# A change to a kernel

A Trainium2 kernel in Tile. Each change is traced through the code before it is run; then its result is given, and at the end why.

## The inputs

From the reference program:

~~~python
kernel_name = 'mk_adj_preln_d2_adj_512_3f3451'
def setup_inputs(seed: int = 0):
    np.random.seed(seed)
    _w = jnp.asarray
    def _rec_inputs():
        import jax
        import jax.numpy as jnp
        _gk = jax.random.key(seed)
        x = -0.0002928 + 1 * jax.random.normal(jax.random.fold_in(_gk, 1), (32, 512, 512), jnp.float32)
        _a = jax.random.bernoulli(jax.random.fold_in(_gk, 2), 0.0078125, (512, 512))
        _af = _a.astype(jnp.float32)
        adj = _af
        return x, adj
    x, adj = _rec_inputs()
    def _L0_gnn_setup():
        import jax, jax.numpy as jnp
        import numpy as np
        B, N, D, H = (4, 2048, 512, 8)
        HD = D // H
        key = jax.random.key(seed)
        ks = jax.random.split(key, 10)
        x = jax.random.normal(ks[0], (B, N, D), dtype=jnp.float32)
        adj = (jax.random.uniform(ks[1], (N, N)) < 0.1).astype(jnp.float32)
        s = 1.0 / np.sqrt(D)
        Wq = jax.random.normal(ks[2], (D, D), dtype=jnp.float32) * s
        Wk = jax.random.normal(ks[3], (D, D), dtype=jnp.float32) * s
        Wv = jax.random.normal(ks[4], (D, D), dtype=jnp.float32) * s
        Wo = jax.random.normal(ks[5], (D, D), dtype=jnp.float32) * s
        bq = jnp.zeros((D,), jnp.float32)
        bk = jnp.zeros((D,), jnp.float32)
        bv = jnp.zeros((D,), jnp.float32)
        bo = jnp.zeros((D,), jnp.float32)
        return {'x': x, 'adj': adj, 'Wq': Wq, 'bq': bq, 'Wk': Wk, 'bk': bk, 'Wv': Wv, 'bv': bv, 'Wo': Wo, 'bo': bo}
    _L0_gnn_all = _L0_gnn_setup()
    _L0_gnn_in = {k: v for k, v in _L0_gnn_all.items() if k in ('Wq', 'bq', 'Wk', 'bk', 'Wv', 'bv', 'Wo', 'bo', )}
    del _L0_gnn_all
    def _L1_gnn_setup():
        import jax, jax.numpy as jnp
        import numpy as np
        ALPHA = 0.2
        key = jax.random.key(seed)
        k0, k1, k2, k3 = jax.random.split(key, 4)
        B, N, C, F = (64, 1024, 512, 512)
        x = jax.random.normal(k0, (B, N, C), dtype=jnp.float32)
        W = jax.random.normal(k1, (C, F), dtype=jnp.float32) * (1.414 / np.sqrt(C + F))
        a = jax.random.normal(k2, (2 * F, 1), dtype=jnp.float32) * (1.414 / np.sqrt(2 * F + 1))
        beta = jnp.ones((1,), dtype=jnp.float32)
        mask = (jax.random.uniform(k3, (N, N)) < 0.3).astype(jnp.float32)
        return {'x': x, 'W': W, 'a': a, 'beta': beta, 'mask': mask}
    _L1_gnn_all = _L1_gnn_setup()
    _L1_gnn_in = {k: v for k, v in _L1_gnn_all.items() if k in ('W', 'a', 'beta', )}
    del _L1_gnn_all
    return {
        "x": x,
        "adj": adj,
        "L0_gnn_Wq": _L0_gnn_in["Wq"],
        "L0_gnn_bq": _L0_gnn_in["bq"],
        "L0_gnn_Wk": _L0_gnn_in["Wk"],
        "L0_gnn_bk": _L0_gnn_in["bk"],
        "L0_gnn_Wv": _L0_gnn_in["Wv"],
        "L0_gnn_bv": _L0_gnn_in["bv"],
        "L0_gnn_Wo": _L0_gnn_in["Wo"],
        "L0_gnn_bo": _L0_gnn_in["bo"],
        "L1_gnn_W": _L1_gnn_in["W"],
        "L1_gnn_a": _L1_gnn_in["a"],
        "L1_gnn_beta": _L1_gnn_in["beta"],
    }
~~~

## The kernel

This version passes the check below. Parts that the changes do not touch are left out, as marked.

~~~python
from contextlib import ExitStack
import concourse.bass as bass
import concourse.tile as tile
from concourse import mybir
from concourse.bass import ts
from concourse.masks import make_identity
from concourse._compat import with_exitstack
F32 = mybir.dt.float32
BF16 = mybir.dt.bfloat16
I32 = mybir.dt.int32
U8 = mybir.dt.uint8
AF = mybir.ActivationFunctionType
ALU = mybir.AluOpType
AX = mybir.AxisListType
BY_HAND = {
    mybir.EngineType.PE, mybir.EngineType.DVE, mybir.EngineType.Pool, mybir.EngineType.Activation,
}
P = 128
HD = 64
NEG = -1e9
EPS = 1e-5
ALPHA = 0.2
VS = 2.0 ** 60
RMAX = 2.0 ** 60
H = 256
A11, A12, NA22, S1, S2, S3, S4 = range(7)
GAP = (13.0, 26.0, 14.0, 24.0)
GAPS = {0: (14.0, 1.0, 4.0, 24.0), 1: (12.0, 12.0, 2.0, 14.0)}
LAST_GAPS = (3.0, 14.0, 12.0, 3.0)
def product(nc, out, lhsT, rhs, start=True, stop=True, onto=False):
    for s in range(0, out.shape[0], HD):
        nc.tensor.matmul(
            out[s : s + HD], lhsT[:, s : s + HD], rhs, start=start, stop=stop, skip_group_check=onto
        )
def bcast_rows(ap, n):
    return bass.AP(tensor=ap.tensor, offset=ap.offset, ap=[[0, P], [1, n]])
# ... lines 37 to 54 left out
):
    nc = tc.nc
    B, N, D = x.shape
    T = N // P
    C = D // P
    NP = D // P
    const = ctx.enter_context(tc.tile_pool(name="const", bufs=1))
    def ctile(shape, name, dt=F32):
        return const.tile(shape, dt, name=name, tag=name)
    wq, wk, wv, wo, w1 = (ctile([P, 7, 2, H], n) for n in ("wq", "wk", "wv", "wo", "w1"))
# ... lines 65 to 89 left out
    dram = ctx.enter_context(tc.tile_pool(name="dram", bufs=2, space=bass.MemoryType.DRAM))
    def as_row(dst, col, name, mix=False):
        d = dram.tile([N], F32, name=f"row_{name}", tag="row")
        if mix:
            nc.sync.dma_start(d.rearrange("(p t) -> p t", t=T), col)
        else:
            nc.sync.dma_start(d.rearrange("(t p) -> p t", p=P), col, allow_slow_non_contiguous=True)
        nc.sync.dma_start(dst, d.unsqueeze(0).to_broadcast([P, N]))
    def mixed(ap):
        return ap.rearrange("p (q t) -> p t q", t=T)
# ... lines 100 to 102 left out
    work = fast.enter_context(tc.tile_pool(name="work", bufs=2))
    psum = fast.enter_context(tc.tile_pool(name="psum", bufs=1, space=bass.MemoryType.PSUM))
    def wtile(shape, name, tag, bufs, dt=F32):
        return work.tile(shape, dt, name=name, tag=tag, bufs=bufs)
    clock = {"pe": 0.0, "dve": 0.0}
    at_ends = [True]
    spare, ends = [], []
    def run_spare(i):
        _, ready, cost, fn, _ = spare.pop(i)
        clock["dve"] = max(clock["dve"], ready) + cost
        fn()
    def pe(us):
        clock["pe"] += us
        till = clock["pe"] + (1.0 if at_ends[0] else 0.4)
        while True:
            due = [i for i, (_, t, _) in enumerate(ends) if t <= till]
            fits = [
                (by, i) for i, (_, t, cost, _, by) in enumerate(spare)
                if max(clock["dve"], t) + cost <= till
            ]
            if due:
                ends.pop(due[0])[2]()
            elif fits:
                run_spare(min(fits)[1])
            else:
                return
    def dve(us):
        clock["dve"] = max(clock["dve"], clock["pe"]) + us
    def later(key, wait, by, cost, fn):
        now = max(clock["dve"], clock["pe"])
        spare.append((key, now + wait, cost, fn, now + by))
    def then(key, fn, wait=0.0):
        ends.append((key, clock["dve"] + wait, fn))
    def need(key):
        waits = at_ends[0] and key not in ("e", "es") and any(e[0] == key for e in spare + ends)
        run_all(key)
        if waits:
            clock["pe"] = max(clock["pe"], clock["dve"])
    def run_all(key):
        while True:
            mine = [i for i, e in enumerate(ends) if e[0] == key]
            todo = [i for i, e in enumerate(spare) if e[0] == key]
            if mine:
                ends.pop(mine[0])[2]()
            elif todo:
                run_spare(todo[0])
            else:
                return
    adj_sb = []
    adj_b = wtile([P, T, N], "adj_b", "oP", 3, BF16)
    def load_adj():
        for t in range(T):
            r = wtile([P, N], f"adj_{t}", "at", 4)
            nc.sync.dma_start(r, adj[ts(t, P), :])
            adj_sb.append(r)
    def turn_adj(k):
        p = psum.tile([P, N], F32, name=f"pa_{k}", tag=("po", "pd", "s")[k % 3])
        for t in range(T):
            nc.tensor.transpose(p[:, ts(t, P)], adj_sb[t][:, ts(k, P)], ident)
        nc.scalar.copy(adj_b[:, k, :], p)
        pe(0.5)
    def edges():
        one = wtile([P, P], "one", "rd", 1, BF16)
        nc.vector.memset(one, 1.0)
        p = psum.tile([P, N], F32, name="pe8", tag="pd")
        for k in range(T):
            nc.tensor.matmul(p, one, adj_b[:, k, :], start=k == 0, stop=k == T - 1)
        nc.vector.tensor_scalar(edge8, p, 0.0, HD ** -0.5, op0=ALU.not_equal, op1=ALU.mult)
    def masks():
        def mask(k):
            nc.vector.scalar_tensor_tensor(
                maskT[:, k, :], edge8, HD ** 0.5, adj_b[:, k, :], op0=ALU.mult, op1=ALU.subtract
            )
        def keep(k):
            nc.vector.tensor_copy(mixed(adjT[:, k, :]), adj_b[:, k, :].rearrange("p (t q) -> p t q", t=T))
        def other(t):
            sq = wtile([P, N], f"sq_{t}", "y", 3)
            nc.vector.scalar_tensor_tensor(sq, adj_sb[t], -1.0, adj_sb[t], op0=ALU.add, op1=ALU.mult)
            nc.vector.tensor_reduce(
                bad[:, t : t + 1], sq, axis=AX.X, op=ALU.max, apply_absolute_value=True
            )
        for k in range(T):
            mask(k)
            dve(0.75)
            later("bad", 40.0, 200.0, 0.75, lambda k=k: keep(k))
        for t in range(T):
            later("bad", 60.0, 200.0, 1.35, lambda t=t: other(t))
    def load_blocks(w, ap, name, queue):
        a21 = wtile([P, 2, H], f"a21_{name}", "hn", 4)
        for dst, r, c in ((w[:, A11], 0, 0), (w[:, NA22], 1, 1), (a21, 0, 1), (w[:, A12], 1, 0)):
            queue.dma_start(dst, ap[ts(r, H), ts(c, H)].rearrange("(c p) f -> p c f", p=P))
        return a21
    def combine(eng, w, a21, scale=None):
        if scale is not None:
            for t in (w[:, A11], w[:, A12], w[:, NA22], a21):
                eng.tensor_scalar(t, t, scale, 1.0, op0=ALU.mult, op1=ALU.mult)
        combine_first(eng, w, a21)
        combine_rest(eng, w, a21)
    def combine_first(eng, w, a21):
        eng.tensor_tensor(w[:, S1], a21, w[:, NA22], op=ALU.add)
    def combine_rest(eng, w, a21):
        eng.tensor_tensor(w[:, S2], w[:, S1], w[:, A11], op=ALU.subtract)
        eng.tensor_tensor(w[:, S3], w[:, A11], a21, op=ALU.subtract)
        eng.tensor_tensor(w[:, S4], w[:, A12], w[:, S2], op=ALU.subtract)
        eng.tensor_scalar(w[:, NA22], w[:, NA22], -1.0, 1.0, op0=ALU.mult, op1=ALU.mult)
    def value_row(a21, bvr):
        p = psum.tile([P, D], F32, name="pc", tag="x")
        for c in range(C):
            for o, blocks in enumerate(((wo[:, A11], wo[:, A12]), (a21, wo[:, NA22]))):
                product(
                    nc, p[:, ts(o, H)], bvr[:, c, :], blocks[c // 2][:, c % 2, :],
                    start=c == 0 and o == 0, stop=c == C - 1 and o == 1,
                )
        nc.vector.tensor_add(c_row, c_row, p)
        combine(nc.gpsimd, wo, a21)
    def row_constants():
        wa2 = wtile([P, 2, C, 2], "wa2", "wa2", 1)
        wa = wtile([P, 2, C], "wa", "wa", 1)
        def dot(g, c, o, ar):
            blocks = ((w1[:, A11], w1[:, A12]), (aw, w1[:, NA22]))
            scr = wtile([P, H], f"scr_{g}_{c}_{o}", "y", 3)
            nc.vector.tensor_tensor_reduce(
                scr, blocks[o][c // 2][:, c % 2, :], ar[:, ts(o, H)], 1.0, 0.0,
                op0=ALU.mult, op1=ALU.add, accum_out=wa2[:, g, c, o : o + 1],
            )
            if c == C - 1 and o == 1:
                nc.vector.tensor_tensor(wa[:, g, :], wa2[:, g, :, 0], wa2[:, g, :, 1], op=ALU.add)
                as_row((wa1_r, wa2_r)[g], wa[:, g, :], f"wa{g}")
                if g == 1:
                    combine(nc.gpsimd, w1, aw)
        for g in range(2):
            ar = wtile([P, D], f"a_{g}", ("s1", "as")[g], 1)
            nc.sync.dma_start(ar, bass.AP(tensor=a.tensor, offset=a.offset + g * D, ap=[[0, P], [1, D]]))
            for c in range(C):
                for o in range(2):
                    later("wa", 40.0, 75.0, 0.5, lambda g=g, c=c, o=o, ar=ar: dot(g, c, o, ar))
    def stats(src, name, mv):
        st = wtile([P, 6], f"st_{name}", "st", 4)
        nc.vector.bn_stats(st, src)
        nc.vector.bn_aggr(mv, st)
    def root(rstd, mv):
        nc.vector.tensor_scalar_add(rstd, mv[:, :, 1], EPS)
        nc.gpsimd.tensor_tensor(rstd, rstd, mhalf[:, : rstd.shape[1]], op=ALU.pow)
    def load(b):
        xs = []
        for t in range(T):
            r = wtile([P, D], f"x_{b}_{t}", "x", 4)
            (nc.scalar if b == 0 and t % 2 else nc.sync).dma_start(r, x[b, ts(t, P), :])
            xs.append(r)
        return xs
    def norm0(b, xs, wait=30.0, more=10.0):
        mv = wtile([P, T, 2], f"mv0_{b}", "mv0", 2)
        rstd = wtile([P, T], f"rs0_{b}", "rs0", 2)
        def first(t):
            stats(xs[t], f"a{b}_{t}", mv[:, t, :])
            n = T if b else 2
            if (t + 1) % n == 0:
                root(rstd[:, t + 1 - n : t + 1], mv[:, t + 1 - n : t + 1, :])
                for u in range(t + 1 - n, t + 1):
                    later(("x", b), more, more + 5.0, 0.55, lambda u=u: second(u))
        def second(t):
            nc.vector.tensor_scalar(
                xs[t], xs[t], mv[:, t, 0:1], rstd[:, t : t + 1], op0=ALU.subtract, op1=ALU.mult
            )
        for t in range(T):
            later(("x", b), wait, wait + 20.0, 0.95, lambda t=t: first(t))
    def pair(b, name, p, tag, bufs):
        return wtile([P, 2, N], f"{name}_{b}_{p}", tag, bufs)
    def block(pairs, k):
        i, j = divmod(k, 2)
        return pairs[i][:, :, ts(j, H)]
    def combos(b, name, pairs):
        b11, b12, b21, b22 = (block(pairs, k) for k in range(4))
        t2, t3 = (wtile([P, 2, H], f"{name}{i}_{b}", "T", 5) for i in (2, 3))
        nc.gpsimd.tensor_tensor(t3, b22, b12, op=ALU.subtract)
        nc.gpsimd.tensor_tensor(b12, b12, b11, op=ALU.subtract)
        nc.gpsimd.tensor_tensor(t2, b22, b12, op=ALU.subtract)
        return {"b11": b11, "b21": b21, "b22": b22, "t1": b12, "t2": t2, "t3": t3}
    def first_combo(b, name, pair0, eng):
        t1 = wtile([P, 2, H], f"{name}1_{b}", "T", 5)
        eng.tensor_tensor(t1, pair0[:, :, H:], pair0[:, :, :H], op=ALU.subtract)
        return t1
    def other_combos(b, name, pairs, t1):
        b11, b12, b21, b22 = (block(pairs, k) for k in range(4))
        t2, t3 = (wtile([P, 2, H], f"{name}{i}_{b}", "T", 5) for i in (2, 3))
        nc.gpsimd.tensor_tensor(t2, b22, t1, op=ALU.subtract)
        nc.gpsimd.tensor_tensor(t3, b22, b12, op=ALU.subtract)
        return {"b11": b11, "b21": b21, "b22": b22, "t1": t1, "t2": t2, "t3": t3}
    def fourth(b, name, B):
        B["t4"] = wtile([P, 2, H], f"{name}4_{b}", "T", 5)
        nc.gpsimd.tensor_tensor(B["t4"], B["t2"], B["b21"], op=ALU.subtract)
    def turn(b, st):
        xs = st["x"]
        need(("x", b))
        h = [pair(b, "hT", i, "hP", 2) for i in range(2)]
        def turned(p, c):
            for t in range(T):
                nc.tensor.transpose(p[:, ts(t, P)], xs[t][:, ts(c, P)], ident)
        def second(c, tag):
            p = psum.tile([P, 1 if c == 2 else 2, N], F32, name=f"pn{c}_{b}", tag=tag)[:, 0, :]
            turned(p, c)
            nc.scalar.activation(h[1][:, c - 2, :], p, AF.Relu)
        def first():
            p = psum.tile([P, 2, N], F32, name=f"pn0_{b}", tag="s")
            for c in range(2):
                turned(p[:, c, :], c)
            nc.scalar.activation(h[0], p, AF.Relu)
        if b:
            second(2, "po")
        first()
        if not b:
            second(2, "po")
        second(3, "qz")
        pe(2.4)
        st["h"] = h
    def seven(name, w, B, tokens, one, two, scale=1.0, more=None):
        def times(p, a, bl, start, onto=False):
            for m in range(2):
                for c in range(2):
                    wb, hb = w[:, a, c, :], B[bl][:, c, :]
                    lhsT, rhs = (hb, wb) if tokens else (wb, hb)
                    product(
                        nc, p[:, ts(m, H)], lhsT[:, ts(m, P)], rhs,
                        start=start and m == 0 and c == 0, stop=m == 1 and c == 1, onto=onto,
                    )
            pe(1.73)
        def tile1(tag):
            return psum.tile([P, N], F32, name=f"{tag}_{name}", tag=tag)
        x_ = tile1("x")
        times(x_, A11, "b11", True)
        y_ = tile1("y")
        nc.scalar.copy(y_, x_)
        yield
        qz = psum.tile([P, 2, N], F32, name=f"qz_{name}", tag="qz")
        z_ = qz[:, 1, :]
        times(qz[:, 0, :], S1, "t1", True)
        q_ = wtile([P, N], f"q5_{name}", "q5", 1)
        nc.scalar.activation(q_, qz[:, 0, :], AF.Copy, scale=scale)
        if more:
            more(q_)
        yield
        times(y_, S2, "t2", False, onto=True)
        nc.scalar.copy(z_, y_)
        yield
        times(x_, A12, "b21", False, onto=True)
        one(0, 0, x_)
        yield
        times(z_, S3, "t3", False, onto=True)
        two(1, 1, z_, q_)
        yield
        times(y_, S4, "b22", False, onto=True)
        two(0, 1, y_, q_)
        yield
        times(z_, NA22, "t4", False, onto=True)
        one(1, 0, z_)
    def halves(p):
        return p[:, 0:H], p[:, H:]
    def proj_q(b, st):
        q = st["qT"] = [wtile([P, N], f"qT_{b}_{f}", "qT", 4) for f in range(C)]
        def one(i, k, p):
            for m, ph in enumerate(halves(p)):
                f = 2 * i + m
                nc.vector.scalar_tensor_tensor(
                    q[f][:, ts(k, H)], ph, bq_c[:, f : f + 1], edge8[:, ts(k, H)],
                    op0=ALU.add, op1=ALU.mult,
                )
                dve(0.4)
        def two(i, k, p, r):
            for m, (ph, rh) in enumerate(zip(halves(p), halves(r))):
                f = 2 * i + m
                qh = q[f][:, ts(k, H)]
                nc.vector.scalar_tensor_tensor(
                    qh, ph, bq_c[:, f : f + 1], rh, op0=ALU.add, op1=ALU.add
                )
                dve(0.4)
                nc.gpsimd.tensor_tensor(qh, qh, edge8[:, ts(k, H)], op=ALU.mult)
        return seven(f"q{b}", wq, st["hT"], False, one, two)
    def proj_k(b, st):
        kT = st["kT"] = [wtile([P, N], f"kT_{b}_{f}", "kT", 4) for f in range(C)]
        def one(i, k, p):
            for m, ph in enumerate(halves(p)):
                f = 2 * i + m
                nc.scalar.activation(
                    kT[f][:, ts(k, H)], ph, AF.Identity, bias=bk_c[:, f : f + 1]
                )
        def two(i, k, p, r):
            for m, (ph, rh) in enumerate(zip(halves(p), halves(r))):
                f = 2 * i + m
                nc.vector.scalar_tensor_tensor(
                    kT[f][:, ts(k, H)], ph, bk_c[:, f : f + 1], rh, op0=ALU.add, op1=ALU.add
                )
                dve(0.4)
        return seven(f"k{b}", wk, st["hT"], False, one, two)
    def quarter(p):
        return p.rearrange("p (t f) -> p t f", t=2)
    def proj_v(b, st):
        v = st["v"] = [pair(b, "v", i, "vP", 2) for i in range(2)]
        def one(i, k, p):
            nc.scalar.copy(v[k][:, :, ts(i, H)], quarter(p))
        def two(i, k, p, r):
            nc.vector.tensor_tensor(v[k][:, :, ts(i, H)], quarter(p), quarter(r), op=ALU.add)
            dve(0.75)
        return seven(f"v{b}", wv, st["hT"], True, one, two)
    held, finished = [], set()
    def release():
        while held:
            held.pop(0)()
    def gap(b, j):
        return (LAST_GAPS if b == B - 1 else GAPS.get(b, GAP))[j]
    def scores(b, j, k, st, tag):
        if tag == "xy":
            ps = [psum.tile([P, N], F32, name=f"ps{s}_{b}_{j}_{k}", tag=tag[s]) for s in range(2)]
        else:
            p = psum.tile([P, 2, N], F32, name=f"ps_{b}_{j}_{k}", tag=tag)
            ps = [p[:, s, :] for s in range(2)]
        for s in range(2):
            rows = slice(s * HD, (s + 1) * HD)
            nc.tensor.matmul(
                ps[s], st["kT"][j][rows, ts(k, P)], st["qT"][j][rows, :], start=True, stop=True
            )
        pe(0.87)
# ... lines 424 to 430 left out
        else:
# ... lines 432 to 434 left out
            dve(1.2)
        st["e"][j].append(e)
        early = (b, j) == (0, 1)
        def total(k, e):
            if k == 1:
                st["es"][j] = wtile([P, 2, N], f"es_{b}_{j}", "es", 1)
            one, es = (st["e"][j][0] if k == 1 else st["es"][j]), st["es"][j]
            (nc.gpsimd if early else nc.vector).tensor_tensor(es, one, e, op=ALU.add)
        def rest():
            nc.scalar.activation(e, e, AF.Exp)
            if k and early:
                total(k, e)
            elif k:
                held.append(lambda: later(
                    "es", 2.2 if k < T - 1 and b > 1 else 1.2, gap(b, j) - 6.0 + k, 1.9 if j == 2 and b > 1 else 1.2,
                    lambda: total(k, e)
                ))
                if b > 1 or ((b, j - 1) if j else (b - 1, NP - 1)) in finished or (b, j) == (0, 0):
                    release()
        if k < T - 1:
            rest()
        else:
            then("e", rest)
    def values(b, j, st):
        need("e")
        need("es")
        po = st["po"] = psum.tile([P, N], F32, name=f"po_{b}_{j}", tag="po")
        e, v = st["e"][j], st["v"]
        for k in range(T):
            for s in range(2):
                nc.tensor.matmul(
                    po[s * HD : (s + 1) * HD, :],
                    v[k // 2][:, k % 2, (2 * j + s) * HD : (2 * j + s + 1) * HD],
                    e[k][:, s, :], start=k == 0, stop=k == T - 1,
                )
        pe(3.5)
        if j % 2 == 0:
            st["o"].append(pair(b, "oT", j // 2, "oP", 3))
        nc.scalar.copy(st["o"][j // 2][:, j % 2, :], po)
    def finish(b, j, st):
        need("rd")
        if (b, j) == (B - 1, NP - 1):
            return finish_last(b, j, st)
        pd = psum.tile([P, N], F32, name=f"pd_{b}_{j}", tag="pd")[:, :H]
        for s in range(2):
            for k in range(2):
                r = (2 * s + k) * 32
                nc.tensor.matmul(
                    pd[r : r + 32, :], ones[:, :32], st["es"][j][:, s, ts(k, H)], start=True, stop=True
                )
        pe(0.55)
        o = st["o"][j // 2][:, j % 2, :]
        rd = wtile([P, N], f"rd_{b}_{j}", "rd", 1)
        rq = rd[:, :H]
        def divide():
            nc.vector.reciprocal(rq, pd)
            then("rd", spread)
        def spread():
            d = dram.tile([2, N], F32, name=f"rd_{b}_{j}", tag="rd")
            nc.scalar.activation(pd, rq, AF.Copy, accum_out=rsum[:, b, j : j + 1])
            nc.scalar.dma_start(d.rearrange("s (k q) -> (s k) q", k=2), rq[0:P:32, :])
            for s in range(2):
                nc.sync.dma_start(rd[s * HD : (s + 1) * HD, :], d[s : s + 1, :].to_broadcast([HD, N]))
            then("rd", lambda: nc.gpsimd.tensor_tensor(o, o, rd, op=ALU.mult), 6.0)
        finished.add((b, j))
        release()
        later("rd", 0.0, gap(b, (j + 1) % NP) - 4.0 if (b, j) != (0, NP - 1) else 0.0, 1.7, divide)
    def finish_last(b, j, st):
        pd = psum.tile([P, N], F32, name=f"pd_{b}_{j}", tag="pd")
        for s in range(2):
            nc.tensor.matmul(
                pd[s * HD : (s + 1) * HD, :], ones[:, :HD], st["es"][j][:, s, :], start=True, stop=True
            )
        pe(0.95)
        o = st["o"][j // 2][:, j % 2, :]
        def divide(k):
            nc.vector.reciprocal(pd[:, ts(k, H)], pd[:, ts(k, H)])
            if k:
                nc.vector.tensor_tensor(o, o, pd, op=ALU.mult)
        finished.add((b, j))
        st["largest"] = lambda: nc.scalar.activation(
            pd, pd, AF.Copy, accum_out=rsum[:, b, j : j + 1]
        )
        for k in range(2):
            later("rd", 0.0, 0.0, 1.7 + 0.7 * k, lambda k=k: divide(k))
    def residual(b, st, i, tag="x1", bufs=3):
        if tag == "x":
            rs = [wtile([P, 1, D], f"x1_{b}_{i}_{t}", tag, bufs) for t in range(2)]
        else:
            rs = [pair(b, "x1", i, tag, bufs)]
        n = 2 // len(rs)
        for u, r in enumerate(rs):
            nc.sync.dma_start(
                r, x[b, ts(i * len(rs) + u, n * P), :].rearrange("(t p) f -> p t f", p=P)
            )
            for t in range(n):
                nc.gpsimd.tensor_tensor(r[:, t, :], r[:, t, :], c_row, op=ALU.add)
        st["x1"].append(rs)
    def x1_of(st, t):
        rs = st["x1"][t // 2]
        return rs[t % 2][:, 0, :] if len(rs) > 1 else rs[0][:, t % 2, :]
    def out_proj(b, st):
        x1 = st["x1"]
        st["mv"] = wtile([P, T, 2], f"mv1_{b}", "mv1", 2)
        st["s12"] = wtile([P, 2, T], f"s12_{b}", "s12", 2)
        st["hn"] = [None] * T
        def parts(k, i, p):
            n = 2 // len(x1[k])
            for u, r in enumerate(x1[k]):
                yield r[:, :, ts(i, H)], quarter(p)[:, u * n : (u + 1) * n, :]
        def add(i, k, p):
            for r, p_ in parts(k, i, p):
                nc.vector.scalar_tensor_tensor(r, p_, 1.0 / VS, r, op0=ALU.mult, op1=ALU.add)
                dve(0.75 if len(x1[k]) == 1 else 0.45)
        def one(i, k, p):
            add(i, k, p)
            if i == 1:
                norm1(b, st, (0, 1))
        def two(i, k, p, r):
            add(i, k, p)
            if i == 0:
                norm1(b, st, (2, 3))
        def more(q_):
            def share(i):
                for r, q in parts(1, i, q_):
                    nc.gpsimd.tensor_tensor(r, r, q, op=ALU.add)
            share(1)
            st["share"] = lambda: share(0)
        return seven(f"w{b}", wo, st["oT"], True, one, two, 1.0 / VS, more)
    def norm1(b, st, rows):
        key = ("hn", b)
        mv = st["mv"][:, rows[0] : rows[-1] + 1, :]
        rstd = wtile([P, 2], f"rs1_{b}_{rows[0]}", "rs1", 2)
        def first(i):
            t = rows[i]
            stats(x1_of(st, t), f"b{b}_{t}", mv[:, i, :])
            if i:
                root(rstd, mv)
                later(key, 2.5, 6.0, 0.4, second)
        def second():
            nb = wtile([P, 2], f"nb_{b}_{rows[0]}", "nb", 2)
            nc.vector.scalar_tensor_tensor(nb, mv[:, :, 0], -1.0, rstd, op0=ALU.mult, op1=ALU.mult)
            def rest(i):
                t = rows[i]
                hn = wtile([P, D], f"hn_{b}_{t}", "hn" if b < B - 1 else "kT", 4)
                nc.scalar.activation(
                    hn, x1_of(st, t), AF.Relu,
                    bias=nb[:, i : i + 1], scale=rstd[:, i : i + 1],
                )
                st["hn"][t] = hn
                for g, r in ((0, wa1_r), (1, wa2_r)):
                    later(key, 1.2, 10.0, 0.8, lambda t=t, g=g, r=r: third(t, g, r))
            for i in range(2):
                then(key, lambda i=i: rest(i), 1.8 * i)
        def third(t, g, r):
            scr = wtile([P, D], f"scr_{b}_{t}_{g}", "y", 3)
            nc.vector.tensor_tensor_reduce(
                scr, st["hn"][t], r, 1.0, 0.0, op0=ALU.mult, op1=ALU.add,
                accum_out=st["s12"][:, g, t : t + 1],
            )
            st["dots"] += 1
            if st["dots"] == 2 * T:
                logits(b, st)
        for i in range(2):
            later(key, 0.0, 6.0, 0.95, lambda i=i: first(i))
    def logits(b, st):
        need("bad")
        s12 = st["s12"]
        row = wtile([P, N], f"s1_{b}", "s1", 1)
        as_row(row, s12[:, 0, :], f"s1_{b}", mix=True)
        def start(k):
            z = wtile([P, N], f"at_{b}_{k}", "at" if b < B - 1 else "qT", 4)
            nc.vector.scalar_tensor_tensor(
                z, row, s12[:, 1, k : k + 1], adjT[:, k, :], op0=ALU.add, op1=ALU.mult
            )
            nc.vector.scalar_tensor_tensor(z, z, ALPHA, z, op0=ALU.mult, op1=ALU.max)
            st["at"].append(z)
            def rest():
                nc.scalar.activation(z, z, AF.Exp)
                if k:
                    later(("at", b), 1.0, 8.0, 0.75, total)
            def total():
                if k == 1:
                    st["as"] = wtile([P, N], f"as_{b}", "as", 1)
                nc.vector.tensor_tensor(st["as"], st["at"][0] if k == 1 else st["as"], z, op=ALU.add)
            then(("at", b), rest)
        for k in range(T):
            later(("at", b), 4.5, 20.0, 1.5, lambda k=k: start(k))
    def diagonal(b, st):
        need(("hn", b))
        need(("at", b))
        pd = psum.tile([P, T, HD], F32, name=f"pe_{b}", tag="x")
        for t in range(T):
            product(nc, pd[:, t, :], mixed(st["as"])[:, t, :], ones[:, :HD], start=True, stop=True)
        pe(0.25)
        bd = wtile([P, T], f"bd_{b}", "bd", 2)
        nc.vector.tensor_scalar(bd, pd[:, :, 0], beta_b, 1.0, op0=ALU.mult, op1=ALU.mult)
        for k in range(T):
            d = mixed(st["at"][k])[:, k, :]
            nc.vector.scalar_tensor_tensor(d, ident, bd[:, k : k + 1], d, op0=ALU.mult, op1=ALU.add)
        rd = wtile([P, T], f"rd1_{b}", "rd1", 2)
        nc.vector.reciprocal(rd, pd[:, :, 0])
        st["rd1"] = rd
        dve(3.0)
        nc.vector.tensor_tensor(dmax[:, 0, :], dmax[:, 0, :], pd[:, :, 0], op=ALU.max)
        nc.vector.scalar_tensor_tensor(fin, st["mv"], 0.0, fin, op0=ALU.mult, op1=ALU.add)
        nc.vector.tensor_tensor(dmax[:, 1, :], dmax[:, 1, :], rd, op=ALU.max)
    def gather(b, c, st):
        p = psum.tile([P, N], F32, name=f"pg_{b}_{c}", tag="xy"[c % 2])
        for k in range(T):
            product(
                nc, p, st["hn"][k][:, ts(c, P)], st["at"][k], start=k == 0, stop=k == T - 1
            )
        pe(3.43)
        if c % 2 == 0:
            st["g"].append(pair(b, "gT", c // 2, "hP", 2))
        g = st["g"][c // 2][:, c % 2, :]
        nc.scalar.copy(g.rearrange("p (t q) -> p t q", t=T), mixed(p))
    def final(b, st):
        x1, r = st["x1"], st["rd1"]
        def elu(i, k, s):
            y = wtile([P, N], f"y_{b}_{i}_{k}", "y", 3)
            for t in range(2):
                nc.scalar.activation(
                    y[:, ts(t, H)], s[:, ts(t, H)], AF.Exp, scale=r[:, 2 * k + t : 2 * k + t + 1]
                )
            nc.vector.tensor_scalar(y, y, 1.0, -1.0, op0=ALU.min, op1=ALU.add)
            for t in range(2):
                nc.vector.scalar_tensor_tensor(
                    y[:, ts(t, H)], s[:, ts(t, H)], r[:, 2 * k + t : 2 * k + t + 1], y[:, ts(t, H)],
                    op0=ALU.mult, op1=ALU.max,
                )
            dve(2.0)
            n = 2 // len(x1[k])
            for u, x_ in enumerate(x1[k]):
                yu = quarter(y)[:, u * n : (u + 1) * n, :]
                (nc.vector if b == B - 2 else nc.gpsimd).tensor_tensor(
                    yu, yu, x_[:, :, ts(i, H)], op=ALU.add
                )
            nc.sync.dma_start(
                out[b, ts(k, H), ts(i, H)].rearrange("(t p) f -> p t f", p=P), quarter(y)
            )
        def one(i, k, p):
            elu(i, k, p)
        def two(i, k, p, q):
            s = p if i == 0 else wtile([P, N], f"yq_{b}_{i}_{k}", "y", 3)
            nc.vector.tensor_tensor(s, p, q, op=ALU.add)
            dve(0.75)
            elu(i, k, s)
        return seven(f"y{b}", w1, st["gB"], True, one, two)
    states = {}
    def new_state(b):
        states[b] = {
            "x": load(b), "e": [[] for _ in range(NP)], "es": {}, "o": [], "x1": [], "at": [], "g": [],
            "dots": 0,
        }
        norm0(b, states[b]["x"], *((70.0, 4.0) if b > 2 else (20.0, 4.0) if b > 1 else (6.0, 2.0)))
    def unit(b, j):
        s = states.get(b)
        done = (b, j - 1) if j else (b - 1, NP - 1)
        if done[0] in states:
            values(*done, states[done[0]])
        if s is not None and j < NP:
            for k, tag in enumerate(("s", "xy", "qz", "s")):
                scores(b, j, k, s, tag)
    def denominators(b, j):
        done = (b, j - 1) if j else (b - 1, NP - 1)
        if done[0] in states:
            finish(*done, states[done[0]])
    def step(b):
        cur, nxt = states.get(b), states.get(b + 1)
        prev, old = states.get(b - 1), states.get(b - 2)
        def run(pieces):
            for _ in pieces:
                pass
        def V():
            run(proj_v(b, cur))
        def G(cs=range(C)):
            for c in cs:
                gather(b - 2, c, old)
        def first_y(g):
            states[g]["pieces"] = final(g, states[g])
            next(states[g]["pieces"])
        def y_(g):
            first_y(g)
            more_y(g)
        def more_y(g):
            st = states[g]
            for _ in range(2):
                next(st["pieces"])
            B = st["gB"]
            B["t4"] = B["t2"]
            nc.gpsimd.tensor_tensor(B["t4"], B["t2"], B["b21"], op=ALU.subtract)
        def z_(g):
            run(states[g]["pieces"])
        def Y():
            y_(b - 2)
            z_(b - 2)
        def most_of_y():
            y_(b - 2)
            run_all(("at", b - 1))
            for _ in range(3):
                next(old["pieces"])
        def X():
            old["gB"] = combos(b - 2, "vT", old["g"])
        def G1():
            G((0, 1))
            t1 = first_combo(b - 2, "vT", old["g"][0], nc.gpsimd)
            G((2, 3))
            old["gB"] = other_combos(b - 2, "vT", old["g"], t1)
        def turned():
            turn(b + 1, nxt)
            if b + 2 < B:
                new_state(b + 2)
        def W():
            most_of_w()
            run(prev["pieces"])
        def most_of_w():
            need("wa")
            fourth(b - 1, "uT", prev["oT"])
            prev["pieces"] = out_proj(b - 1, prev)
            for k in range(6):
                next(prev["pieces"])
                if k == 1:
                    prev["share"]()
                elif k == 2 and b == B:
                    run_all(("at", b - 2))
        def H_():
            nxt["hT"] = combos(b + 1, "tT", nxt["h"])
        def K():
            fourth(b + 1, "tT", nxt["hT"])
            run(proj_k(b + 1, nxt))
        def U():
            need("rd")
            if b == B:
                prev["oT"] = other_combos(b - 1, "uT", prev["o"], prev["t1"])
            else:
                prev["oT"] = combos(b - 1, "uT", prev["o"])
        def M():
            pieces = out_proj(b - 1, prev)
            for _ in range(3):
                next(pieces)
            fourth(b - 1, "uT", prev["oT"])
            prev["share"]()
            run(pieces)
        def T1():
            cur["t1"] = first_combo(b, "uT", cur["o"][0], nc.gpsimd)
        parts = {
            "V": V, "D": lambda: diagonal(b - 2, old), "G": G, "Y": Y, "N": turned, "W": W,
            "y": lambda: y_(b - 3), "z": lambda: z_(b - 3), "X": X, "M": M, "g": G1,
            "K": K, "U": U, "H": H_, "r": lambda: residual(b - 1, prev, 0),
            "t": T1, "n": lambda: run_all(("hn", b - 1)), "J": judge,
            "R": lambda: residual(b - 1, prev, 1, *{B: ("e", 4), B - 1: ("x", 4)}.get(b, ())),
            "Q": lambda: run(proj_q(b + 1, nxt)),
            "p": lambda: first_y(b - 3), "q": lambda: more_y(b - 3), "v": lambda: prev["largest"](),
            "m": lambda: run_all(("hn", b - 2)),
            "i": most_of_w, "l": lambda: run(prev["pieces"]),
            "P": most_of_y, "E": lambda: diagonal(b - 1, prev), "S": lambda: z_(b - 2),
            "f": lambda: residual(b, cur, 0, "x", 4),
            "c": lambda: value_row(ao, bvr), "w": row_constants,
        }
        order = {
            0: "0.V1.NH2c.3wK.Q", 1: "0.VUrR1.W2.NH3K.Q", B - 1: "0.VDU1.rRGX2.W3.ft",
            B: "0p.qmURzviDlngPES", B + 1: "gJY",
        }.get(b, "0.VDU1.rgY2.RMNH3.KQ")
        unit_ = 0
        at_ends[0] = b < 2 or b >= B - 1
        for part in order:
            if part.isdigit():
                unit_ = int(part)
                unit(b, unit_)
            elif part == ".":
                denominators(b, unit_)
            else:
                parts[part]()
        states.pop(b - 3, None)
    def judge():
        ok = wtile([P, T, 6], "ok", "ok", 1)
# ... lines 813 to 816 left out
        nc.vector.tensor_scalar(ok[:, :, 4], bad, 0.0, 1.0, op0=ALU.is_equal, op1=ALU.mult)
        rm = wtile([P, NP], "rm", "rm", 1)
        nc.vector.tensor_reduce(rm, rsum.rearrange("p b j -> p j b"), axis=AX.X, op=ALU.max)
        nc.vector.tensor_scalar(ok[:, :, 5], rm, RMAX, 1.0, op0=ALU.is_le, op1=ALU.mult)
        okm = wtile([P, 1], "okm", "okm", 1)
        nc.vector.tensor_reduce(okm, ok, axis=AX.XY, op=ALU.min)
        p = psum.tile([1, 1], F32, name="pok", tag="s")
        nc.tensor.matmul(p, okm, ones[:, 0:1], start=True, stop=True)
        nc.vector.tensor_scalar(flag, p, P - 0.5, 1.0, op0=ALU.is_lt, op1=ALU.mult)
    with tc.manual_schedule(engines=BY_HAND):
# ... lines 827 to 832 left out
        y_ = psum.tile([P, N], F32, name="y_first", tag="y")
        qz = psum.tile([P, 2, N], F32, name="qz_first", tag="qz")
        for _ in range(4):
            for p in (y_, qz[:, 0, :], qz[:, 1, :]):
                for t in range(T):
                    product(nc, p[:, ts(t, P)], ones, ident, start=t == 0, stop=t == T - 1)
        need(("x", 0))
        combine_first(nc.vector, wk, ak)
        turn(0, states[0])
# ... lines 842 to 846 left out
        combine(nc.gpsimd, wq, aq)
        for i, _ in enumerate(proj_k(0, states[0])):
            if 0 < i < T + 1:
                turn_adj(i - 1)
        av = load_blocks(wv, Wv, "v", nc.sync)
        new_state(1)
        ao = load_blocks(wo, Wo, "o", nc.sync)
        aw = load_blocks(w1, W, "w1", nc.sync)
        edges()
        masks()
        combine(nc.gpsimd, wv, av, VS)
        for _ in proj_q(0, states[0]):
            pass
# ... lines 860 to 864 left out
    with tc.If(again > 0):
        general_path(
            tc, x, adj, out, beta_b, ident, mhalf,
            ((wq, Wq), (wk, Wk), (wv, Wv), (wo, Wo), (w1, W)), (bq_c, bk_c), (bv, bo, a),
        )
def general_path(tc, x, adj, out, beta_b, ident, mhalf, weights, cols, rows):
    nc = tc.nc
    B, N, D = x.shape
    T = N // P
    C = D // P
# ... lines 875 to 879 left out
    wq, wk, wv, wo, w1 = plain
    bq_c, bk_c = cols
    with ExitStack() as ctx:
        work = ctx.enter_context(tc.tile_pool(name="gwork", bufs=1))
        psum = ctx.enter_context(tc.tile_pool(name="gpsum", bufs=1, space=bass.MemoryType.PSUM))
        def wt(shape, name):
            return work.tile(shape, F32, name="g_" + name, tag="g_" + name)
        def pt(shape, name):
            return psum.tile(shape, F32, name="g_" + name, tag="g_p" + name[:2])
# ... lines 889 to 895 left out
        wa, wa2 = wt([P, 2, C], "wa"), wt([P, C, P], "wa2")
# ... lines 897 to 909 left out
        pr, prT, oT = wt([P, T, N], "pr"), wt([P, T, N], "prT"), wt([P, C, N], "oT")
        mv, rstd, st = wt([P, T, 2], "mv"), wt([P, T], "rstd"), wt([P, 6], "st")
        mx, den, s1 = wt([P, T], "mx"), wt([P, T], "den"), wt([P, T], "s1")
        def norm_relu_T():
            for t in range(T):
                nc.vector.bn_stats(st, xt[:, t, :])
                nc.vector.bn_aggr(mv[:, t, :], st)
            nc.vector.tensor_scalar_add(rstd, mv[:, :, 1], EPS)
            nc.gpsimd.tensor_tensor(rstd, rstd, mhalf, op=ALU.pow)
            for t in range(T):
                nc.vector.tensor_scalar(
                    xn[:, t, :], xt[:, t, :], mv[:, t, 0:1], rstd[:, t : t + 1],
                    op0=ALU.subtract, op1=ALU.mult,
                )
            turned(xn, hT, AF.Relu)
        def turned(src, dst, func):
            for k in range(T):
                p = pt([P, N], "tr")
                for t in range(T):
                    nc.tensor.transpose(p[:, ts(t, P)], src[:, t, ts(k, P)], ident)
                nc.scalar.activation(dst[:, k, :], p, func)
        def tok(lhs, w, t):
            p = pt([P, D], "mm")
            for c in range(C):
                nc.tensor.matmul(p, lhs[:, c, ts(t, P)], w[:, c, :], start=c == 0, stop=c == C - 1)
            return p
# ... lines 936 to 1018 left out
_INS = [
# ... lines 1020 to 1022 left out
_OUTS = [((32, 512, 512), "float32")]
def kernel(**inputs):
# ... lines 1025 to 1031 left out
    for name in _INS:
        a = _np.ascontiguousarray(inputs[name])
        arrays[f"in_{name}_dram"] = a
        args.append(nc.dram_tensor(f"in_{name}_dram", a.shape, _mybir.dt.from_np(a.dtype), kind="ExternalInput").ap())
    for i, (shape, dtype) in enumerate(_OUTS):
        dt = _mybir.dt.from_np(_np.dtype(dtype))
        args.append(nc.dram_tensor(f"out_{i}_dram", shape, dt, kind="ExternalOutput").ap())
# ... lines 1039 to 1044 left out
~~~

## The check

Each version is built for the chip and then run in the instruction-level simulator with its race detector on. The run must end, and the outputs must be finite and agree with the reference within bounds. A version can fail by a data race, a semaphore race, a deadlock, NaN or inf, wrong values, a read of memory that it has not written, or a refusal by the build. The simulator fills memory that was never written with NaN and refuses most reads of bytes that still belong to an earlier tile. Tile gives a tile its slot at its first write; tiles of one tag take their slots in the order in which the code first writes them, while other ready work may be reordered; a deadlock over slots is found when the kernel is built. The race detector takes semaphore waits and drains, with what follows from them, as order. Queue order serves between TensorE's matmuls and transposes, except in the row-tile case below; on another engine it does not order a compute instruction's write after an earlier compute instruction's read, whatever the distance. It also counts as data races, when nothing orders them, two engines on one PSUM bank and 32-partition quadrant, reads included; two matmuls from different row tiles of one tiling mode into one bank and quadrant; and two Pool instructions in which different Q7 cores both read or both write the same 16 partitions, the cores being counted from each operand's start partition. A wait on an engine's compute instruction covers its earlier compute instructions. Most reads of SBUF or PSUM bytes last written under another tensor's name are refused, padding included.

## Change 1, to the kernel above

~~~diff
--- before.py
+++ after.py
@@ -235,7 +235,7 @@
             nc.sync.dma_start(ar, bass.AP(tensor=a.tensor, offset=a.offset + g * D, ap=[[0, P], [1, D]]))
             for c in range(C):
                 for o in range(2):
-                    later("wa", 40.0, 75.0, 0.5, lambda g=g, c=c, o=o, ar=ar: dot(g, c, o, ar))
+                    later("wa", 40.0, 90.0, 1.2, lambda g=g, c=c, o=o, ar=ar: dot(g, c, o, ar))
     def stats(src, name, mv):
         st = wtile([P, 6], f"st_{name}", "st", 4)
         nc.vector.bn_stats(st, src)
@@ -315,7 +315,7 @@
         second(3, "qz")
         pe(2.4)
         st["h"] = h
-    def seven(name, w, B, tokens, one, two, scale=1.0, more=None):
+    def seven(name, w, B, tokens, one, two, scale=1.0, more=None, pair_="qz"):
         def times(p, a, bl, start, onto=False):
             for m in range(2):
                 for c in range(2):
@@ -333,7 +333,7 @@
         y_ = tile1("y")
         nc.scalar.copy(y_, x_)
         yield
-        qz = psum.tile([P, 2, N], F32, name=f"qz_{name}", tag="qz")
+        qz = psum.tile([P, 2, N], F32, name=f"qz_{name}", tag=pair_)
         z_ = qz[:, 1, :]
         times(qz[:, 0, :], S1, "t1", True)
         q_ = wtile([P, N], f"q5_{name}", "q5", 1)
@@ -446,7 +446,7 @@
                 total(k, e)
             elif k:
                 held.append(lambda: later(
-                    "es", 2.2 if k < T - 1 and b > 1 else 1.2, gap(b, j) - 6.0 + k, 1.9 if j == 2 and b > 1 else 1.2,
+                    "es", 2.2 if k < T - 1 and b > 1 else 1.2, gap(b, j) - 6.0 + k, 1.9 if j == 2 else 1.2,
                     lambda: total(k, e)
                 ))
                 if b > 1 or ((b, j - 1) if j else (b - 1, NP - 1)) in finished or (b, j) == (0, 0):
@@ -473,7 +473,7 @@
         nc.scalar.copy(st["o"][j // 2][:, j % 2, :], po)
     def finish(b, j, st):
         need("rd")
-        if (b, j) == (B - 1, NP - 1):
+        if b == B - 1 and j >= NP - 2:
             return finish_last(b, j, st)
         pd = psum.tile([P, N], F32, name=f"pd_{b}_{j}", tag="pd")[:, :H]
         for s in range(2):
@@ -500,7 +500,7 @@
         release()
         later("rd", 0.0, gap(b, (j + 1) % NP) - 4.0 if (b, j) != (0, NP - 1) else 0.0, 1.7, divide)
     def finish_last(b, j, st):
-        pd = psum.tile([P, N], F32, name=f"pd_{b}_{j}", tag="pd")
+        pd = psum.tile([P, N], F32, name=f"pd_{b}_{j}", tag=("pd", "po")[j % 2])
         for s in range(2):
             nc.tensor.matmul(
                 pd[s * HD : (s + 1) * HD, :], ones[:, :HD], st["es"][j][:, s, :], start=True, stop=True
@@ -512,9 +512,9 @@
             if k:
                 nc.vector.tensor_tensor(o, o, pd, op=ALU.mult)
         finished.add((b, j))
-        st["largest"] = lambda: nc.scalar.activation(
+        st["largest"].append(lambda: nc.scalar.activation(
             pd, pd, AF.Copy, accum_out=rsum[:, b, j : j + 1]
-        )
+        ))
         for k in range(2):
             later("rd", 0.0, 0.0, 1.7 + 0.7 * k, lambda k=k: divide(k))
     def residual(b, st, i, tag="x1", bufs=3):
@@ -560,7 +560,7 @@
                     nc.gpsimd.tensor_tensor(r, r, q, op=ALU.add)
             share(1)
             st["share"] = lambda: share(0)
-        return seven(f"w{b}", wo, st["oT"], True, one, two, 1.0 / VS, more)
+        return seven(f"w{b}", wo, st["oT"], True, one, two, 1.0 / VS, more, "s" if b == B - 1 else "qz")
     def norm1(b, st, rows):
         key = ("hn", b)
         mv = st["mv"][:, rows[0] : rows[-1] + 1, :]
@@ -572,6 +572,7 @@
                 root(rstd, mv)
                 later(key, 2.5, 6.0, 0.4, second)
         def second():
+            need("wa")
             nb = wtile([P, 2], f"nb_{b}_{rows[0]}", "nb", 2)
             nc.vector.scalar_tensor_tensor(nb, mv[:, :, 0], -1.0, rstd, op0=ALU.mult, op1=ALU.mult)
             def rest(i):
@@ -675,8 +676,16 @@
                 out[b, ts(k, H), ts(i, H)].rearrange("(t p) f -> p t f", p=P), quarter(y)
             )
         def one(i, k, p):
-            elu(i, k, p)
+            if b == B - 2 and i == 0:
+                st["elu"] = [lambda: elu(i, k, p)]
+            else:
+                elu(i, k, p)
         def two(i, k, p, q):
+            if b == B - 2:
+                st["elu"].append(lambda: add(i, k, p, q))
+            else:
+                add(i, k, p, q)
+        def add(i, k, p, q):
             s = p if i == 0 else wtile([P, N], f"yq_{b}_{i}_{k}", "y", 3)
             nc.vector.tensor_tensor(s, p, q, op=ALU.add)
             dve(0.75)
@@ -686,7 +695,7 @@
     def new_state(b):
         states[b] = {
             "x": load(b), "e": [[] for _ in range(NP)], "es": {}, "o": [], "x1": [], "at": [], "g": [],
-            "dots": 0,
+            "dots": 0, "largest": [],
         }
         norm0(b, states[b]["x"], *((70.0, 4.0) if b > 2 else (20.0, 4.0) if b > 1 else (6.0, 2.0)))
     def unit(b, j):
@@ -735,6 +744,16 @@
             run_all(("at", b - 1))
             for _ in range(3):
                 next(old["pieces"])
+        def rest_of_y():
+            block0, *others = old["elu"]
+            others[0]()
+            block0()
+            others[1]()
+            z_(b - 2)
+        def last_sums_behind():
+            while any(e[0] == ("hn", b - 2) for e in spare):
+                run_spare(next(i for i, e in enumerate(spare) if e[0] == ("hn", b - 2)))
+            run_all("rd")
         def X():
             old["gB"] = combos(b - 2, "vT", old["g"])
         def G1():
@@ -750,7 +769,6 @@
             most_of_w()
             run(prev["pieces"])
         def most_of_w():
-            need("wa")
             fourth(b - 1, "uT", prev["oT"])
             prev["pieces"] = out_proj(b - 1, prev)
             for k in range(6):
@@ -786,16 +804,16 @@
             "t": T1, "n": lambda: run_all(("hn", b - 1)), "J": judge,
             "R": lambda: residual(b - 1, prev, 1, *{B: ("e", 4), B - 1: ("x", 4)}.get(b, ())),
             "Q": lambda: run(proj_q(b + 1, nxt)),
-            "p": lambda: first_y(b - 3), "q": lambda: more_y(b - 3), "v": lambda: prev["largest"](),
-            "m": lambda: run_all(("hn", b - 2)),
+            "p": lambda: first_y(b - 3), "q": lambda: more_y(b - 3), "v": lambda: [f() for f in prev["largest"]],
+            "m": lambda: run_all(("hn", b - 2)), "k": last_sums_behind,
             "i": most_of_w, "l": lambda: run(prev["pieces"]),
-            "P": most_of_y, "E": lambda: diagonal(b - 1, prev), "S": lambda: z_(b - 2),
+            "P": most_of_y, "E": lambda: diagonal(b - 1, prev), "S": rest_of_y,
             "f": lambda: residual(b, cur, 0, "x", 4),
             "c": lambda: value_row(ao, bvr), "w": row_constants,
         }
         order = {
             0: "0.V1.NH2c.3wK.Q", 1: "0.VUrR1.W2.NH3K.Q", B - 1: "0.VDU1.rRGX2.W3.ft",
-            B: "0p.qmURzviDlngPES", B + 1: "gJY",
+            B: "k0pq.mURzviDlngPES", B + 1: "gJY",
         }.get(b, "0.VDU1.rgY2.RMNH3.KQ")
         unit_ = 0
         at_ends[0] = b < 2 or b >= B - 1
~~~

### Trace

1. The hunks, in order.
- `row_constants`: the "wa" jobs get deadline 90 and cost 1.2.
- `seven`: new argument `pair_`, the PSUM tag of the two-bank tile `qz_*`.
- `scores`: the cost of `total` is 1.9 for every j == 2.
- `finish`: (B-1, 2) now also goes to `finish_last`.
- `finish_last`: tag "pd" for j = 2, "po" for j = 3; `largest` becomes a list.
- `out_proj`: batch B-1 takes "s" in place of "qz".
- `norm1.second`: gains `need("wa")`; `most_of_w` loses it.
- `final`: for b == B-2, `elu` of block (0,0) and both `two` bodies are stored in `st["elu"]`; `add` is split out.
- `new_state`: `"largest": []`.
- `step`: `rest_of_y`, `last_sums_behind`, part "k", "S" and "v" rewired; the order for B is `"k0pq.mURzviDlngPES"`.

2. Costs and deadlines. These move DVE jobs between PE pieces of the emitted order. Does a job with a required place escape? "wa" jobs are forced by `need("wa")`, "es" jobs by `need("es")` in `values`. Both calls still stand before the readers.

3. `need("wa")` inside `second`. Batch 0's `norm1` first runs during `out_proj(0)` in step 1. `third` reads `wa1_r` and `wa2_r`, and is queued only by `rest`, which `second` queues after its `need("wa")`. So `as_row` is emitted before any `third`. The tag "hn" (4 slots) holds aw; `hn_0_0` is created in `rest`, after the last `dot` and `combine(nc.gpsimd, w1, aw)`. Tags "s1" and "as" hold the two `ar` tiles, and their next users come from `logits`, later still. Nested popping is safe: `pe` and `run_all` rebuild their index lists on each pass. `out_proj` itself reads wo, not w1. No fault here.

4. `finish_last` for j = 2. With B = 32, in step 31 `unit(31,3)` runs `values(31,2)` and the following "." runs `finish(31,2)`. `pd_31_2` takes the full bank "pd". The previous owner `pd_31_1` was last read by its `spread`; the `need("rd")` at the top of `finish` emits that first. Then `unit(32,0)` runs `values(31,3)` into `po_31_3`, copied out by ScalarE, and after `pq` the "." writes `pd_31_3` in "po". Its predecessor's last reader, the copy, is already emitted. `divide` works in place on PSUM, and `nc.vector.tensor_tensor(o, o, pd)` has one PSUM input, which VectorE allows. `finish_last` omits `release()`; is something left in `held`? For b > 1 `rest` calls `release()` itself, so the list is empty. "v" follows "k", whose `run_all("rd")` ran the divides of (31,2), and U, whose `need("rd")` ran those of (31,3), so both `largest` closures come after their reciprocals.

5. `out_proj(31)` in "s". The last earlier "s" tile is `ps_31_3_3`, read by the scores' consumers, which are emitted by `need("e")` in `values(31,3)`. The next user is `pok` in `judge`, a step later. "s" is a two-bank tag for pairs, as "qz" is. Per tag the banks are x 1, y 1, po 1, pd 1, s 2, qz 2, eight in all; with `bufs=1` each tag has one slot.

6. Part "k" in step 32. `last_sums_behind` drains spare jobs of ("hn", 30); jobs still in `ends` remain for "m" or `need(("hn", 30))`. `run_all("rd")` emits the divides of (31,2), whose tile exists. Nothing is skipped.

7. `final(30)`, the deferred jobs. In step 32 "P" calls `y_(30)`: `first_y` does one `next`, `more_y` two, `most_of_y` three more.
- next 1: `x_ = tile1("x")`, A11 product, copy to `y_`.
- next 2: `qz[:,0]`, `q_`.
- next 3: S2 onto `y_`, copy to `z_`.
- next 4: A12 onto `x_`, then `one(0, 0, x_)`. As b == B-2 and i == 0, only `st["elu"] = [lambda: elu(i, k, p)]` happens. No read of the finished `x_` is emitted.
- next 5: S3 onto `z_`, `two(1,1)` appended.
- next 6: S4 onto `y_`, `two(0,1)` appended.
The closures bind their own call's i, k, p, so the indices are right.

8. `rest_of_y` in "S": `others[0]()` adds (1,1) from `z_`, `block0()` reads `x_`, `others[1]()` reads `y_`, then `z_(30)` accumulates NA22 onto `z_`. The read of `z_` precedes that write, so values are right if S is reached with the banks intact.

9. What stands between P and S? The order ends "PES", and "E" is `diagonal(31)`. It has `pd = psum.tile([P, T, HD], F32, name=f"pe_{b}", tag="x")`, 4 × 64 × 4 = 1024 bytes, one bank, in the same single-slot tag "x". Does `x_y30` still own that slot at the first product into `pe_31`? Its remaining accessors are `elu(0,0,x_)`: two ScalarE Exp and two VectorE `scalar_tensor_tensor`. All are emitted in S, after E. Before the change they were emitted inside next 4, before E.

10. Is the circle closed, or can the elu slip ahead? `tc.manual_schedule(engines=BY_HAND)` names PE, DVE, Pool and Activation, so DVE's order is the written one. PE: the first product of `pe_31` waits for the release of `x_y30`. That release waits for the VectorE reads in `block0`. On DVE those stand behind `nc.vector.tensor_scalar(bd, pd[:, :, 0], ...)` and `reciprocal(rd, pd[:, :, 0])` of E, which wait for the PE products. Thus PE waits on DVE, and DVE on PE. ScalarE's Exp may run, but it cannot complete the release.

11. Could a nested scheduler call run the stored closures early? `st["elu"]` is in neither `spare` nor `ends`; only `rest_of_y` calls it. `need(("hn", 31))` and `need(("at", 31))` in `diagonal` do not touch it. Another slot does not exist: the psum pool has `bufs=1` and the tile call passes no other count. The cycle arises once, at the end, on every schedule that keeps the written order.

12. Other tiles held over E include `y_y30`, `qz_y30` and `q5_y30`. `diagonal` allocates only "x", "bd" and "rd1", so none of those adds a fault. Parts of `scores`, `judge` and `kernel` are left out and do not bear on this.

13. Weighing: the remaining hunks close. The deferred `elu` leaves `x_` of batch 30 live across `diagonal(31)`, which asks for the same one-slot tag and whose VectorE readers stand ahead of the releasing reads. The forecast is a slot deadlock, found when the kernel is built, before any value or race could matter.

Verdict before the run: it deadlocks (chance of passing: 4 in 100).

### Result

The version deadlocked.

~~~text
DeadlockException: Deadlock detected!
Tile pe_31_26383 (needed by I-26384, InstMatmult from kernel.py::32) is waiting for a slot of tag 'x' of pool 'psum' (bufs=1); all of that tag's slots are held by x_y30_26307.
If the tiles on a line above must be live at the same time, raise bufs= for their tag or give some of them another tag.
  line 1057, in kernel: with _tile.TileContext(nc) as tc:
~~~

## Trying a fix

Steps 9 and 10 found this fault: `pe_31_26383` is the tile of `diagonal(31)`, and `x_y30_26307` is the one holder of tag 'x' (bufs=1), its readers stored until S. A repair must give `pe_31` a free bank; "pd" is free, since "v" emits its last reader, while `E` still hides the deferred `elu`.

~~~diff
--- before.py
+++ after.py
@@ -625,5 +625,5 @@
         need(("hn", b))
         need(("at", b))
-        pd = psum.tile([P, T, HD], F32, name=f"pe_{b}", tag="x")
+        pd = psum.tile([P, T, HD], F32, name=f"pe_{b}", tag="pd" if b == B - 1 else "x")
         for t in range(T):
             product(nc, pd[:, t, :], mixed(st["as"])[:, t, :], ones[:, :HD], start=True, stop=True)
~~~

`pe_31` now waits only for `pd_31_2`, whose divides and `largest` copy stand before E, so PE no longer waits for `block0`. The 1024 bytes fit the existing bank, and nothing printed asks for "pd" afterwards. `rd1` has two slots for batches 30 and 31. The remaining risk is a second fault in the other hunks that the build hid, such as a slot order around part "k" or the "s" pair; the printed order shows none. Chance of passing: 84 in 100.

The patched version passed the check.

The run confirms that moving `pe_31` out of tag "x" breaks the circle, and that no second fault of the other hunks shows in the check; the version was not run on a chip. The patch cures the fault. The word "must" before the patch is too strong: calling `block0` before `E` would also remove this circle, though no such version was run. The patch keeps all of the change, including `elu` stored until S. In exchange `pe_31` waits for the last accesses of `pd_31_2`. No run tested part "k" or the "s" pair alone.

## Why change 1 failed

The deciding rule is that one slot cannot serve two tiles that are live together. It comes from `bufs=1` and from the advice in the message. The starting kernel used tag "x" for both tiles safely because `one` called `elu` at once, inside the advances of `P`. The last reads of `x_` were then written before `E`, and none of them stood behind a VectorE read of `pe_31`.

On a chip. The build stops while the instructions are being ordered, so no program exists and nothing reaches a chip.

The trace in hindsight. The forecast was right. Steps 7, 9 and 10 decided it. Step 10 has one false aside, "ScalarE's Exp may run". `others[0]()` comes before `block0()`, and its Exp reads the `s` that `nc.vector.tensor_tensor(s, p, q, op=ALU.add)` writes behind `diagonal` on DVE. ScalarE, also in `BY_HAND`, is thus stuck before the Exp of block (0,0). The circle stands without it. Two side remarks on earlier tiles are also off. Step 4 says that `pd_31_1` was last read by its `spread`, but `nc.scalar.activation(pd, rq, AF.Copy, ...)` writes `pd` and reads `rq`; the last read is the reciprocal in `divide`, and `need("rd")` emits both. Step 5 says that `need("e")` emits the consumers of `ps_31_3_3`, but the `rest` it forces reads only `e`; the lines of `scores` that read `ps` are not printed. Neither bears on the circle. Recounted: six advances, 1024 bytes, eight banks. The patched version keeps the printed lines of steps 3 to 6 unchanged, which settles those doubts for the check. Steps 10 and 11 take the written order from `manual_schedule`; its effect is not printed, but the message agrees.

To carry over. When a change defers the last reads of a one-slot PSUM tile under a hand-ordered schedule, list every tile of that tag first written between the old and the new place of those reads, and check whether a deferred read waits for that tile's first write, through data or through an engine's written order. Here the tile's own readers, ahead of the deferred reads on VectorE, make that wait.
